# A change to a kernel

A Trainium2 kernel in raw Bass. Each change is traced through the code before it is run; then its result is given, and at the end why.

## The inputs

The reference program's inputs, by name, type and shape:

~~~text
x: float32 [1250, 1024]
src: int32 [40000]
dst: int32 [40000]
L0_gnn_W1: float32 [1024, 1024]
L0_gnn_b1: float32 [1024]
L0_gnn_gamma: float32 [1024]
L0_gnn_beta: float32 [1024]
L0_gnn_W2: float32 [1024, 1024]
L0_gnn_b2: float32 [1024]
L0_mix_Wq: float32 [1024, 1024]
L0_mix_Wk: float32 [1024, 1024]
L0_mix_Wv: float32 [1024, 1024]
L0_mix_proj: float32 [64, 256]
L0_mix_Wo: float32 [1024, 1024]
L0_mix_bo: float32 [1024]
L0_ffn_Wr: float32 [8, 1024]
L0_ffn_W1: float32 [8, 512, 1024]
L0_ffn_W2: float32 [8, 1024, 256]
~~~

## The kernel

This version passes the check below. Parts that the changes do not touch are left out, as marked.

~~~python
from contextlib import ExitStack
import numpy as np
import concourse.bass as bass
from concourse import mybir
F32 = mybir.dt.float32
F32R = mybir.dt.float32r
# ... lines 7 to 12 stand in the diff
N, D = 1250, 1024
T = 125
NT = N // T
KD = D // 128
CW = 418
NP = 3 * CW
# ... lines 19 to 22 left out
NG = NCH // GC
HEADS, DH, FEAT = 16, 64, 256
PAIRS = HEADS // 2
EXP, FF = 8, 256
BN_EPS, LN_EPS, ATT_EPS = 1e-5, 1e-5, 1e-8
COMBOS = ((0, 0), (0, 1), (1, 0))
def slab_steps():
    s = [("H", 1, f) for f in range(KD)] + [("H", 2, f) for f in range(KD)]
    s += [("V", 0), ("K", 0), ("Q", 0)]
# ... lines 32 to 39 stand in the diff
def steps():
    o = [("LNA",)]
    for b in range(NT):
        o.append(("G", b))
# ... lines 44 to 51 left out
    def with_split(key):
        n = SLAB[key] + 1
        return ([("P", n)] if n < len(SLABS) else []) + [key]
# ... lines 55 to 70 left out
    for p in range(PAIRS):
        more = p + 1 < PAIRS
# ... lines 73 to 82 left out
    for f in range(KD):
        o += with_split(("O", f))
        if f:
            o.append(("OT", f - 1))
    o += [("OT", KD - 1), ("LN2",), ("FL", 0)]
    for j in range(NT):
# ... lines 89 to 120 stand in the diff
        small = lambda name, shape, dt=F32: ctx.enter_context(nc.sbuf_tensor(name, shape, dt))
        ident = small("ident", [128, 128])
        onesf = small("onesf", [128, 128])
        zeros = small("zeros", [128, 128], BF16)
# ... lines 125 to 138 left out
        nw = small("nw", [128, 6 * NT])
# ... lines 140 to 143 left out
        rstd = small("rstd", [T, NT])
        bst = small("bst", [128, 3 * 6])
        bmv = small("bmv", [128, 2])
        bsc = small("bsc", [128, 2])
# ... lines 148 to 153 stand in the diff
        BIG = 2 * KD * NP * 4
        big = [at("big_hi", 0, [128, KD, NP], F32R), at("big_lo", BIG // 2, [128, KD, NP], F32R)]
        slab_raw = [at(f"slab_raw{s}", BIG + 4096 * s, [128, KD * 128]) for s in range(2)]
        slab_p = [[at(f"slab_{'hl'[q]}{s}", BIG + 8192 + 8192 * s + 4096 * q, [128, KD, 128], F32R)
                   for q in range(2)] for s in range(2)]
        R = BIG + 24576
# ... lines 160 to 201 left out
        acc = at("acc", R, [T, NT, D])
        gnn_in = [at(f"gnn_in{s}", R + 40960 + 5024 * s, [128, NP]) for s in range(2)]
        otmp = [at(f"otmp{s}", R + 51008 + 5024 * s, [128, NP]) for s in range(2)]
# ... lines 205 to 234 stand in the diff
        oh_ready = [sem(f"oh_ready{j}") for j in range(GC)]
        oh_used = [sem(f"oh_used{j}") for j in range(GC)]
        diag_added = sem("diag_added")
# ... lines 238 to 263 left out
        gnn_landed = [sem(f"gnn_landed{s}") for s in range(2)]
        xr_landed = [sem(f"xr_landed{s}") for s in range(2)]
        ln2_var = sem("ln2_var")
# ... lines 267 to 275 stand in the diff
        dve_done = sem("dve_done")
        wr_zeroed = sem("wr_zeroed")
        wr_hi = sem("wr_hi")
# ... lines 279 to 281 left out
        def chunks(ap):
            return ap.rearrange("p (q c) -> p q c", c=CW)
        def cols(ps, rows_=128):
            return ps[:rows_, :].rearrange("p (q c) -> p q c", c=512)[:, :, :CW]
        def blocks(ps, n, w, rows_):
            return ps[:rows_, :n * 128].rearrange("p (j c) -> p j c", c=128)[:, :, :w]
# ... lines 288 to 293 left out
        def _(sp):
            sp.dma_start(dsti[:, :], dst_cols).then_inc(edges_in, 16)
            sp.dma_start(srci[:, :], src_cols).then_inc(edges_in, 16)
            sp.dma_start(grp_i[:, :], dst_groups).then_inc(edges_in, 16)
# ... lines 298 to 314 left out
            for k in ORDER:
# ... lines 316 to 320 left out
                elif k[0] == "LNB":
                    i = k[1]
                    sp.wait_ge(act_done, ACTED[k])
# ... lines 324 to 328 left out
                    sp.dma_start(xs_d[0].rearrange("f p (j c) -> j p f c", c=128)[i],
                                 x0t[i % 2][:, :].rearrange("p (f c) -> p f c", c=128)
                                 ).then_inc(x0_stored[i % 2], 16)
# ... lines 332 to 337 stand in the diff
                        load_xs(2, 0)
                        load_xs(2, 1)
                    if t + 2 < KD:
                        sp.wait_ge(dve_done, DVED[k])
                        load_xs(layer, t + 2)
                elif k[0] == "P":
                    n = k[1]
                    if n + 2 < len(SLABS):
                        sp.wait_ge(dve_done, DVED[k])
                        sp.dma_start(slab_raw[n % 2][:, :], slabs[n + 2]).then_inc(slab_landed[n % 2], 16)
                elif k[0] == "HT":
                    sp.wait_ge(act_done, ACTED[k])
                    sp.dma_start(xs_d[1][k[1]], hout[:, :]).then_inc(h_stored, 16)
                elif k[0] == "H" and k[1] == 2:
                    f = k[2]
                    sp.wait_ge(act_done, ACTED[k])
# ... lines 354 to 382 left out
                elif k[0] == "AP":
                    if k[1] + 2 < KD:
                        sp.wait_ge(dve_done, DVED[k])
                        sp.dma_start(at_in[k[1] % 2][:, :], at_d[k[1] + 2]).then_inc(at_landed[k[1] % 2], 16)
                elif k[0] == "O":
                    f = k[1]
                    if f + 2 < KD:
                        sp.wait_ge(dve_done, DVED[k])
                        sp.dma_start(gnn_in[f % 2][:, :], gnn_d[f + 2]).then_inc(gnn_landed[f % 2], 16)
                elif k[0] == "OT":
                    f = k[1]
                    if f + 2 < KD:
                        sp.wait_ge(dve_done, DVED[k])
                        sp.dma_start(x_in[f % 2][:, :, :],
                                     x.rearrange("(j p) (f c) -> f p j c", p=T, c=128)[f + 2]
# ... lines 398 to 416 stand in the diff
            pool.memset(onesf[:, :], 1.0).then_inc(memset_done, 1)
            pool.memset(eps[:, :], LN_EPS).then_inc(memset_done, 1)
            pool.memset(adj[:, :, N:NP].bitcast(F32), 0.0).then_inc(memset_done, 1)
            pool.memset(dinv_b[:, N:NP], 0.0).then_inc(memset_done, 1)
# ... lines 421 to 425 left out
            for k in ORDER:
                if k[0] == "G":
# ... lines 428 to 430 left out
                    pool.wait_ge(act_done, ACTED[k])
                    blk = cnt[b % 2][:, T * b:T * b + T]
                    pool.tensor_tensor(blk, blk, ident[:T, :T], ALU.add).then_inc(diag_added, 1)
                elif k[0] == "MP":
                    pool.wait_ge(dve_done, DVED[("XT", 0)])
# ... lines 436 to 440 left out
                elif k[0] == "LNB":
                    i = k[1]
                    pool.wait_ge(act_done, ACTED[k])
                    pool.wait_ge(pe_landed[i % 2], 16 * (i // 2 + 1))
                    if i >= 2:
# ... lines 446 to 451 stand in the diff
            def link(ins):
                links[0] += 1
                ins.then_inc(achain, 1)
                act.wait_ge(achain, links[0])
            def done(k, ins, free=True):
                ins.then_inc(act_done, 1)
            copy = lambda o, i, **kw: act.activation(o, i, ACT.Copy, **kw)
            for k in ORDER:
# ... lines 460 to 462 left out
                if kind in PSUM_KINDS:
                    u, s = FULL[k], slot_of(k)
                    ps = slot[s]
                    if kind not in ("Z", "VA"):
                        act.wait_ge(psum_full, u)
                if kind == "LNA":
                    for i in range(NT):
# ... lines 470 to 473 left out
                        ins = act.activation(xt[i % 2][:, :], dx[:, i, :], ACT.Square, accum_out=vsum[:, i:i + 1])
# ... lines 475 to 567 left out
                elif kind == "QP":
                    act.activation(chunks(qp_p[0][:, k[3], :]), cols(ps), ACT.Relu).then_inc(act_done, 1)
                elif kind == "AT":
# ... lines 571 to 574 left out
                    if p and h == 0:
                        act.wait_ge(dve_done, DVED[("RC", p - 1)])
                    o, a, b = 64 * h, 64 * h, 64 - 64 * h
                    copy(chunks(num[o:o + 64, :]), cols(ps)[a:a + 64])
                    ins = copy(chunks(nrm[o:o + 64, :]), cols(ps)[b:b + 64], bias=ATT_EPS)
                    ins.then_inc(act_done, 1)
                elif kind == "AP":
                    t = k[1]
                    act.wait_ge(at_landed[t % 2], 16 * (t // 2 + 1))
                    copy(big[0][:, t, :], at_in[t % 2][:, :]).then_inc(act_done, 1)
# ... lines 585 to 587 left out
                elif kind == "R":
                    copy(chunks(lgt[:, :]), cols(ps, 2 * EXP)).then_inc(act_done, 1)
                elif kind == "RT":
# ... lines 591 to 613 stand in the diff
            def link(ins):
                links[0] += 1
                ins.then_inc(chain, 1)
                dve.wait_ge(chain, links[0])
            def tt(o, a, b, op):
                return dve.tensor_tensor(o, a, b, op)
            def ts(o, a, s1, op0, s2=None, op1=None):
                return dve.tensor_scalar(o, a, s1, s2, op0, op1) if op1 is not None else \
                    dve.tensor_scalar(o, a, s1, None, op0)
# ... lines 623 to 661 left out
            for k in ORDER:
# ... lines 663 to 794 left out
                elif kind == "OT":
                    f = k[1]
                    dve.wait_ge(psum_full, u)
# ... lines 798 to 800 left out
                elif kind == "LN2":
                    dve.wait_ge(dve_done, DVED[("OT", KD - 1)])
# ... lines 803 to 806 left out
                    ts(nw[:T, 0:NT], l2mv[:, 1:2 * NT:2], LN_EPS, ALU.add).then_inc(ln2_var, 1)
                    dve.wait_ge(ln2_std, 1)
                    dve.wait_ge(ln2_var, 1)
                    link(newton(rstd[:, :], nw[:T, 0:NT], std[:T, :], NT, T, nw[:, NT:3 * NT]))
                elif kind == "FL":
# ... lines 812 to 817 stand in the diff
                    dve.wait_ge(act_done, ACTED[k])
                    dve.wait_ge(const_in, 16 * 4)
                    l_, rk, rt = lg[:, :, :], rank[:, :, :], rtmp[:, :, :]
                    two = lg2[:, :].rearrange("p (j e) -> p j e", e=2 * EXP)
# ... lines 822 to 832 left out
                    m1, m2, df, ex, w1, w2_ = (rsm[:, NT * i:NT * i + NT] for i in range(6))
# ... lines 834 to 837 left out
                    tt(df, m2, m1, ALU.subtract).then_inc(exp_in, 1)
                    dve.wait_ge(exp_out, 1)
                    link(ts(w2_, ex, 1.0, ALU.add))
                    link(dve.reciprocal(w1, w2_))
                    link(tt(w2_, ex, w1, ALU.mult))
# ... lines 843 to 874 stand in the diff
                u = FULL[k] - 1
                if u >= 2:
                    before = UNITS[u - 2]
# ... lines 878 to 885 stand in the diff
                        ten.wait_ge(act_done, ACTED[before])
            def slab_product(k, ps):
                n = SLAB[k]
                ten.wait_ge(dve_done, DVED[("P", n)])
                w = slab_p[n % 2]
                for kt in range(KD):
                    if k[0] == "O" and k[1] == 0:
                        ten.wait_ge(dve_done, DVED[("AP", kt)])
                    for c, (a, b) in enumerate(COMBOS):
                        for q in range(3):
                            mm = ten.matmul(ps[:, 512 * q:512 * q + CW], w[a][:, kt, :],
# ... lines 897 to 900 left out
            for k in ORDER:
# ... lines 902 to 907 left out
                if kind == "G":
# ... lines 909 to 924 left out
                    for to, at_, w in span:
                        mm = ten.matmul(ps[:T, to:to + w], zeros[:T, :T], iota_t[:, at_:at_ + w],
                                        start=False, stop=True, skip_group_check=True)
                    start = end
                elif kind == "GT":
                    b = k[1]
                    ten.wait_ge(diag_added, b + 1)
                    for j in range(NT):
                        mm = ten.transpose(ps[:T, 128 * j:128 * j + T], cnt[b % 2][:, T * j:T * j + T],
                                           ident[:T, :T])
                elif kind == "DB":
                    ten.wait_ge(diag_ready, 1)
                    for j in range(NT):
                        mm = ten.matmul(ps[:, 128 * j:128 * j + T], onesf[:T, :], diag[:, j, :],
                                        start=True, stop=True)
                elif kind == "Z":
                    _, layer, t = k
                    ten.wait_ge(dve_done, DVED[("ZP", layer, t)])
                    for j in range(NT):
                        for a in range(2):
                            for q in range(3):
# ... lines 946 to 960 stand in the diff
                        src_t = htmp[k[1] % 2]
                        ten.wait_ge(act_done, ACTED[("H", 1, k[1])])
                    elif kind == "VT":
                        src_t = vt
                        ten.wait_ge(act_done, ACTED[("V", k[1])])
                    else:
                        src_t = otmp[k[1] % 2]
                        ten.wait_ge(dve_done, DVED[("O", k[1])])
                    for j in range(NT):
                        mm = ten.transpose(ps[:T, 128 * j:128 * j + 128], src_t[:, T * j:T * j + T], ident[:, :])
                elif kind in ("XT", "FT"):
# ... lines 972 to 975 left out
                    else:
                        src_t = flat[i % 2]
                        ten.wait_ge(dve_done, DVED[("FL", i)])
                    for j in range(KD):
                        mm = ten.transpose(ps[:, 128 * j:128 * j + T], src_t[:, 128 * j:128 * j + 128],
# ... lines 981 to 1017 left out
                elif kind == "AT":
                    p, h = k[1], k[2]
                    ten.wait_ge(dve_done, DVED[("S", p)])
                    ten.wait_ge(dve_done, DVED[("QP", p, h, 1)])
                    for f in range(2):
                        for c, (a, b) in enumerate(COMBOS):
                            for q in range(3):
                                mm = ten.matmul(ps[:, 512 * q:512 * q + CW], s_p[a][:, h, f, :],
                                                qp_p[b][:, f, CW * q:CW * q + CW],
                                                start=(f == 0 and c == 0), stop=(f == 1 and c == 2))
                elif kind == "R":
                    ten.wait_ge(dve_done, DVED[("FT", NT - 1)])
                    for kt in range(KD):
                        for a in range(2):
                            for q in range(3):
                                mm = ten.matmul(ps[:, 512 * q:512 * q + CW],
                                                wr_p[a][:, 2 * EXP * kt:2 * EXP * kt + 128],
                                                big[a][:, kt, CW * q:CW * q + CW],
                                                start=(kt == 0 and a == 0), stop=(kt == KD - 1 and a == 1))
                elif kind == "RT":
                    ten.wait_ge(act_done, ACTED[("R",)])
# ... lines 1039 to 1058 stand in the diff
    ang = (pos * div).astype(np.float32)
    return np.stack([np.sin(ang), np.cos(ang)], axis=-1).reshape(N, D).astype(np.float32)
def kernel(x, src, dst, L0_gnn_W1, L0_gnn_b1, L0_gnn_gamma, L0_gnn_beta, L0_gnn_W2, L0_gnn_b2,
# ... lines 1062 to 1065 left out
    def columns(w):
        return np.asarray(w).reshape(KD, 128, KD, 128).transpose(2, 1, 0, 3).reshape(KD, 128, D)
    by_name = {("H", 1): columns(L0_gnn_W1), ("H", 2): columns(L0_gnn_W2), "V": columns(L0_mix_Wv),
# ... lines 1069 to 1077 stand in the diff
    arrays = {
        "x": f(x),
        "src_cols": f(src).reshape(NCH, CH).T, "dst_cols": f(dst).reshape(NCH, CH).T,
# ... lines 1081 to 1088 left out
        "group_no": np.concatenate([
            np.stack([np.arange(NG) + 1, NG - np.arange(NG)], axis=1),
            np.tile(np.arange(NT) * T, (NG, 1)), np.tile(np.arange(NT) * T + T, (NG, 1))], axis=1
        ).astype(np.float32),
# ... lines 1093 to 1104 stand in the diff
~~~

## The check

Each version is built for the chip and then run in the instruction-level simulator with its race detector on. The run must end, and the outputs must be finite and agree with the reference within bounds. A version can fail by a data race, a semaphore race, a deadlock, NaN or inf, wrong values, a read of memory that it has not written, or a refusal by the build. The simulator fills memory that was never written with NaN and refuses most reads of bytes that still belong to an earlier tile. The race detector takes semaphore waits and drains, with what follows from them, as order. Queue order serves between TensorE's matmuls and transposes, except in the row-tile case below; on another engine it does not order a compute instruction's write after an earlier compute instruction's read, whatever the distance. It also counts as data races, when nothing orders them, two engines on one PSUM bank and 32-partition quadrant, reads included; two matmuls from different row tiles of one tiling mode into one bank and quadrant; and two Pool instructions in which different Q7 cores both read or both write the same 16 partitions, the cores being counted from each operand's start partition. A wait on an engine's compute instruction covers its earlier compute instructions. Most reads of SBUF or PSUM bytes last written under another tensor's name are refused, padding included.

## Change 1, to the kernel above

~~~diff
--- before.py
+++ after.py
@@ -7,6 +7,7 @@
 BF16 = mybir.dt.bfloat16
 F16 = mybir.dt.float16
 I32 = mybir.dt.int32
+U32 = mybir.dt.uint32
 ALU = mybir.AluOpType
 ACT = mybir.ActivationFunctionType
 AX = mybir.AxisListType
@@ -32,8 +33,6 @@
     for p in range(1, PAIRS):
         s += [("K", p), ("Q", p), ("V", p)]
     s += [("O", f) for f in range(KD)]
-    for e in range(EXP):
-        s += [("GA", e, 0), ("VA", e, 0), ("GA", e, 1), ("VA", e, 1)]
     return s
 SLABS = slab_steps()
 SLAB = {k: n for n, k in enumerate(SLABS)}
@@ -89,32 +88,51 @@
         if j + 1 < NT:
             o.append(("FL", j + 1))
         o.append(("FT", j))
-    o += [("R",), ("RT",), ("W2P", 0)]
-    for e in range(EXP):
-        o += with_split(("GA", e, 0))
-        if e:
-            o += [("OUT", e - 1, j) for j in range(NT)] + [("W2P", e)]
-        for key in (("VA", e, 0), ("GA", e, 1), ("VA", e, 1)):
-            o += with_split(key)
-    o += [("OUT", EXP - 1, j) for j in range(NT)]
+    o += [("R",), ("RT",), ("PX",)]
     return o
 ORDER = steps()
 PSUM_KINDS = {"G", "GT", "DB", "Z", "H", "HT", "XT", "V", "VT", "K", "Q", "KK", "QP", "AT",
-              "O", "OT", "FT", "R", "RT", "S", "GA", "VA", "OUT"}
-ACT_KINDS = PSUM_KINDS - {"O", "OT", "OUT"} | {"P", "ZP", "KC", "AP", "W2P", "LNB", "MP"}
+              "O", "OT", "FT", "R", "RT", "PX", "S"}
+ACT_KINDS = PSUM_KINDS - {"O", "OT", "PX"} | {"P", "ZP", "KC", "AP", "LNB", "MP"}
 DVE_KINDS = {"ZP", "Z", "P", "XT", "VT", "K", "Q", "KK", "S", "QP", "RC", "AP", "O", "OT",
-             "FL", "FT", "RT", "W2P", "MP", "VA", "OUT"}
-def numbered(kinds):
-    return {k: n + 1 for n, k in enumerate(k for k in ORDER if k[0] in kinds)}
+             "FL", "FT", "RT", "PX", "MP"}
+def numbered(kinds, order=ORDER):
+    return {k: n + 1 for n, k in enumerate(k for k in order if k[0] in kinds)}
 FULL = numbered(PSUM_KINDS)
 ACTED = numbered(ACT_KINDS)
 DVED = numbered(DVE_KINDS)
 def slot_of(key):
     return (FULL[key] - 1) % 2
-def freed(key):
-    return (FULL[key] - 1) // 2 + 1
-def build(nc, x, src_cols, dst_cols, dst_groups, slabs, w2, wr, proj, feat_rows, consts, group_no, tie,
-          iota, pe, out):
+RT_ = 105
+NRT = 4
+CAP = NRT * RT_
+ROUNDS = -(-N // CAP)
+HALVES = FF // 128
+WS = 2 * HALVES
+NWS = EXP * WS
+def round_steps():
+    o = [("WP", 0), ("WP", 1), ("LS", 0), ("LS", 1), ("W2P", 0)] + [("XE", 0, i) for i in range(NRT)]
+    for e in range(EXP):
+        for n, key in enumerate((("GA", e, 0), ("VA", e, 0), ("GA", e, 1), ("VA", e, 1))):
+            m = WS * e + n + 2
+            o += [("WP", m)] if m < NWS else []
+            o.append(key)
+            if e + 1 < EXP and n >= 2:
+                o.append(("XE", e + 1, n - 2))
+        if e + 1 < EXP:
+            o += [("XE", e + 1, i) for i in range(2, NRT)] + [("W2P", e + 1)]
+        o += [("LS", e + 2)] if e + 2 < EXP else []
+        o += [("OUT", e, i) for i in range(NRT)]
+    return o
+ROUND = round_steps()
+WIDE = numbered({"XE", "OUT"}, ROUND)
+NARROW = numbered({"GA", "VA"}, ROUND)
+R_FULL = numbered({"XE", "OUT", "GA", "VA", "LS"}, ROUND)
+R_ACT = numbered({"WP", "W2P", "XE", "GA", "VA", "OUT"}, ROUND)
+R_DVE = numbered({"WP", "W2P", "XE", "VA", "LS"}, ROUND)
+WIDE_KEYS, NARROW_KEYS = list(WIDE), list(NARROW)
+def build(nc, x, src_cols, dst_cols, dst_groups, slabs, w1, w2, wr, proj, feat_rows, consts, group_no, tie,
+          iota, pe, blank, before, places, tokens, out):
     ctx = ExitStack()
     with ctx:
         sem = lambda name: ctx.enter_context(nc.semaphore(name))
@@ -148,6 +166,12 @@
         l2st = small("l2st", [T, 2 * 6])
         l2mv = small("l2mv", [T, 2 * NT])
         rw = small("rw", [T, NT * EXP])
+        place_no = small("place_no", [RT_, NRT])
+        token = [small(f"token{s}", [RT_, NRT], U32) for s in range(3)]
+        share = [small(f"share{s}", [RT_, NRT]) for s in range(3)]
+        ls_a = small("ls_a", [RT_, NRT])
+        ls_b = small("ls_b", [RT_, NRT])
+        rounds_n = small("rounds_n", [1, 1], I32)
         base = (nc.sbuf_base + 31) // 32 * 32
         def at(name, off, shape, dt=F32):
             return nc.alloc_sbuf_tensor_at(name, shape, dt, offset=base + off)
@@ -205,30 +229,51 @@
         x_in = [at(f"x_in{s}", R + 61056 + 5120 * s, [T, NT, 128]) for s in range(2)]
         at_in = [at(f"at_in{s}", R + 71296 + 5024 * s, [128, NP]) for s in range(2)]
         flat = [at(f"flat{s}", R + 40960 + 4096 * s, [T, D]) for s in range(2)]
-        a_p = [at(f"a_{'hl'[q]}", R + 40960 + 10048 * q, [128, 2, NP], F32R) for q in range(2)]
-        sil = at("sil", R + 61056, [128, NP])
-        actt = at("actt", R + 66080, [128, NP])
-        w2_raw = at("w2_raw", R + 71104, [128, 2, D])
-        w2_p = [at(f"w2_{'hl'[q]}", R + 79296 + 8192 * q, [128, 2, D], F32R) for q in range(2)]
         lg = at("lg", R + 61056, [T, NT, EXP])
-        lgt = at("lgt", R + 40960, [2 * EXP, NP])
-        lg2 = at("lg2", R + 45984, [T, NT * 2 * EXP])
+        lgt = at("lgt", R + 71680, [2 * EXP, NP])
+        lg2 = at("lg2", R + 76800, [T, NT * 2 * EXP])
         cmp_gt = at("cmp_gt", R + 61376, [T, NT, EXP * EXP])
         cmp_ge = at("cmp_ge", R + 66080, [T, NT, EXP * EXP])
         tie_t = at("tie_t", R + 95680, [T, EXP * EXP])
         rank = at("rank", R + 95936, [T, NT, EXP])
         rsm = at("rsm", R + 96256, [T, 8 * NT])
         rtmp = at("rtmp", R + 96576, [T, NT, EXP])
+        xe_p = [[at(f"xe_{'hl'[q]}{s}", 26880 * s + 13440 * q, [128, KD, CAP], F32R) for q in range(2)]
+                for s in range(2)]
+        ws_p = [[at(f"ws_{'hl'[q]}{s}", 53760 + 8192 * s + 4096 * q, [128, KD, 128], F32R)
+                 for q in range(2)] for s in range(3)]
+        pos = at("pos", 78336, [T, NT * EXP])
+        rec = at("rec", 78656, [T, NT, EXP, 6], BF16)
+        ws_raw = [at(f"ws_raw{s}", BIG + 4096 * s, [128, KD * 128]) for s in range(4)]
+        w2_raw = at("w2_raw", BIG + 16384, [128, 2, D])
+        xg = [at(f"xg{s}", R + 16384 * s, [RT_, NRT, D]) for s in range(2)]
+        y = [at(f"y{i}", R + 32768 + 4096 * i, [RT_, D]) for i in range(NRT)]
+        w2_p = [[at(f"w2_{'hl'[q]}{s}", R + 49152 + 16384 * s + 8192 * q, [128, 2, D], F32R)
+                 for q in range(2)] for s in range(2)]
+        a_p = [at(f"a_{'hl'[q]}", R + 81920 + 3360 * q, [128, 2, CAP], F32R) for q in range(2)]
+        sil = at("sil", R + 88640, [128, CAP])
+        actt = at("actt", R + 90336, [128, CAP])
+        hit = at("hit", R + 92032, [T, NT, CAP], BF16)
+        place_iota = at("place_iota", R + 100448, [T, CAP], F16)
+        before_t = at("before_t", R + 101312, [T, 2 * T], F16)
+        sel = at("sel", R + 101824, [T, NT * EXP], F16)
+        tok_t = at("tok_t", R + 97280, [T, NT, 3])
         slot = [ctx.enter_context(nc.psum_tensor(f"slot{s}", [128, 1536], F32)) for s in range(2)]
         kvb = ctx.enter_context(nc.psum_tensor("kvb", [128, 512], F32))
+        lsb = ctx.enter_context(nc.psum_tensor("lsb", [128, 512], F32))
+        wide = [ps_[:, 0:1024] for ps_ in slot]
+        narrow = [slot[0][:, 1024:1024 + CAP], slot[1][:, 1024:1024 + CAP], kvb[:, :CAP]]
         xn_d = nc.dram_tensor("xn_d", [N, D], F32, kind="Internal").ap()
         xs_d = [nc.dram_tensor(f"xs_d{i}", [KD, T, NT * 128], F32, kind="Internal").ap() for i in range(2)]
         gnn_d = nc.dram_tensor("gnn_d", [KD, 128, NP], F32, kind="Internal").ap()
         at_d = nc.dram_tensor("at_d", [KD, 128, NP], F32, kind="Internal").ap()
+        flat_d = nc.dram_tensor("flat_d", [N + CAP, D], F32, kind="Internal").ap()
         const_in = sem("const_in")
         edges_in = sem("edges_in")
         memset_done = sem("memset_done")
         chain = sem("chain")
+        round_chain = sem("round_chain")
+        sel_ready = sem("sel_ready")
         bounds_ready = sem("bounds_ready")
         keys_ready = sem("keys_ready")
         keys_max = sem("keys_max")
@@ -267,9 +312,22 @@
         ln2_std = sem("ln2_std")
         exp_in = sem("exp_in")
         exp_out = sem("exp_out")
+        blanks_in = sem("blanks_in")
+        lists_in = sem("lists_in")
+        flat_stored = [sem(f"flat_stored{s}") for s in range(2)]
+        x2_stored = sem("x2_stored")
+        rounds_ready = sem("rounds_ready")
+        ws_landed = [sem(f"ws_landed{s}") for s in range(4)]
         w2_landed = sem("w2_landed")
+        hits_ready = sem("hits_ready")
+        gathered = [sem(f"gathered{s}") for s in range(2)]
         act_made = sem("act_made")
-        out_stored = sem("out_stored")
+        sp_passed = sem("sp_passed")
+        pool_passed = sem("pool_passed")
+        added = sem("added")
+        expert_full = sem("expert_full")
+        expert_act = sem("expert_act")
+        expert_dve = sem("expert_dve")
         psum_full = sem("psum_full")
         slot_free = [sem(f"slot_free{s}") for s in range(2)]
         act_done = sem("act_done")
@@ -332,6 +390,8 @@
                 elif k[0] == "DEG":
                     load_xs(1, 0)
                     load_xs(1, 1)
+                    sp.dma_start(flat_d[N:N + CAP, :], blank).then_inc(blanks_in, 16)
+                    sp.dma_start(out[N:N + CAP, :], blank).then_inc(blanks_in, 16)
                 elif k[0] == "ZP":
                     _, layer, t = k
                     if layer == 2 and t == 0:
@@ -398,19 +458,36 @@
                                      ).then_inc(xr_landed[f % 2], 16)
                     if f == KD - 1:
                         sp.wait_ge(dve_done, DVED[k])
-                        sp.dma_start(w2_raw[:, :, :].rearrange("p a c -> p (a c)"), w2[0]).then_inc(w2_landed, 16)
                         sp.dma_start(tie_t[:, :], tie).then_inc(const_in, 16)
-                elif k[0] == "W2P":
-                    e = k[1]
-                    if e + 1 < EXP:
-                        sp.wait_ge(dve_done, DVED[k])
-                        sp.dma_start(w2_raw[:, :, :].rearrange("p a c -> p (a c)"), w2[e + 1]
-                                     ).then_inc(w2_landed, 16)
-                elif k[0] == "OUT" and k[1] == EXP - 1:
-                    j = k[2]
+                        sp.dma_start(place_iota[:, :], iota[:, 0:CAP]).then_inc(lists_in, 16)
+                        sp.dma_start(before_t[:, :], before).then_inc(lists_in, 16)
+                        sp.dma_start(place_no[:, :], places).then_inc(lists_in, 16)
+                        sp.dma_start(tok_t[:, :, :].rearrange("p j c -> p (j c)"), tokens).then_inc(lists_in, 16)
+                        for j in range(NT):
+                            sp.dma_start(out[T * j:T * j + T, :], acc[:, j, :]).then_inc(x2_stored, 16)
+                elif k[0] == "FL":
+                    j = k[1]
                     sp.wait_ge(dve_done, DVED[k])
-                    sp.dma_start(out[T * j:T * j + T, :], acc[:, j, :]).then_inc(out_stored, 16)
-            sp.wait_ge(out_stored, 16 * NT)
+                    sp.dma_start(flat_d[T * j:T * j + T, :], flat[j % 2][:, :]).then_inc(flat_stored[j % 2], 16)
+            sp.wait_ge(rounds_ready, 1)
+            rounds = sp.value_load(rounds_n[0:1, 0:1], min_val=1, max_val=ROUNDS)
+            with sp.Fori(0, rounds) as r:
+                def load_ws(m):
+                    sp.dma_start(ws_raw[m % 4][:, :], w1[m]).then_inc(ws_landed[m % 4], 16)
+                def load_w2(e):
+                    sp.dma_start(w2_raw[:, :, :].rearrange("p a c -> p (a c)"), w2[e]).then_inc(w2_landed, 16)
+                for m in range(4):
+                    load_ws(m)
+                load_w2(0)
+                for k in ROUND:
+                    if k[0] == "WP" and k[1] + 4 < NWS:
+                        sp.wait_ge(expert_dve, r * len(R_DVE) + R_DVE[k])
+                        load_ws(k[1] + 4)
+                    elif k[0] == "W2P" and k[1] + 1 < EXP:
+                        sp.wait_ge(expert_dve, r * len(R_DVE) + R_DVE[k])
+                        load_w2(k[1] + 1)
+                sp.wait_ge(expert_dve, (r + 1) * len(R_DVE))
+                sp.sem_inc(sp_passed, 1)
         @block.gpsimd
         def _(pool):
             pool.memset(zeros[:, :], 0.0).then_inc(memset_done, 1)
@@ -446,6 +523,35 @@
                         pool.wait_ge(x0_stored[i % 2], 16 * (i // 2))
                     pool.tensor_tensor(x0t[i % 2][:, :], xn[i % 2][:, :], pet[i % 2][:, :], ALU.add
                                        ).then_inc(x0_ready, 1)
+            pool.wait_ge(blanks_in, 32)
+            pool.wait_ge(x2_stored, 16 * NT)
+            for s in range(2):
+                pool.wait_ge(flat_stored[s], 16 * NT // 2)
+            pool.wait_ge(rounds_ready, 1)
+            rounds = pool.value_load(rounds_n[0:1, 0:1], min_val=1, max_val=ROUNDS)
+            with pool.Fori(0, rounds) as r:
+                def gather(e):
+                    pool.wait_ge(expert_dve, r * len(R_DVE) + R_DVE[("LS", e)])
+                    if e >= 2:
+                        pool.wait_ge(expert_full, r * len(R_FULL) + R_FULL[("XE", e - 2, NRT - 1)])
+                    pool.sem_inc(pool_passed, 1)
+                    for i in range(NRT):
+                        pool.indirect_dma_start(xg[e % 2][:, i, :], None, flat_d,
+                                                bass.IndirectOffsetOnAxis(ap=token[e % 3][:, i:i + 1], axis=0)
+                                                ).then_inc(gathered[e % 2], 16)
+                gather(0)
+                gather(1)
+                for e in range(EXP):
+                    if e + 2 < EXP:
+                        gather(e + 2)
+                    if e:
+                        pool.wait_ge(added, r * (16 * NRT * EXP) + 16 * NRT * e)
+                    for i in range(NRT):
+                        pool.wait_ge(expert_act, r * len(R_ACT) + R_ACT[("OUT", e, i)])
+                        pool.sem_inc(pool_passed, 1)
+                        pool.indirect_dma_start(out, bass.IndirectOffsetOnAxis(ap=token[e % 3][:, i:i + 1], axis=0),
+                                                y[i][:, :], None, compute_op=ALU.add).then_inc(added, 16)
+                pool.wait_ge(added, (r + 1) * (16 * NRT * EXP))
         @block.scalar
         def _(act):
             links = [0]
@@ -591,23 +697,53 @@
                     copy(lg2[:, :], ps[:T, :NT * 2 * EXP]).then_inc(act_done, 1)
                     act.wait_ge(exp_in, 1)
                     act.activation(rsm[:, 3 * NT:4 * NT], rsm[:, 2 * NT:3 * NT], ACT.Exp).then_inc(exp_out, 1)
-                elif kind == "W2P":
-                    e = k[1]
-                    act.wait_ge(w2_landed, 16 * (e + 1))
-                    if e:
-                        act.wait_ge(psum_full, FULL[("OUT", e - 1, NT - 1)])
-                    copy(w2_p[0][:, :, :], w2_raw[:, :, :]).then_inc(act_done, 1)
-                elif kind == "GA":
-                    e, t = k[1], k[2]
-                    if e == 0 and t == 0:
-                        act.wait_ge(dve_done, DVED[("RT",)])
-                    elif 2 * e + t:
-                        act.wait_ge(act_made, 2 * e + t)
-                    act.activation(chunks(sil[:, :]), cols(ps), ACT.Silu).then_inc(act_done, 1)
-                elif kind == "VA":
-                    e, t = k[1], k[2]
-                    act.wait_ge(act_made, 2 * e + t + 1)
-                    copy(a_p[0][:, t, :], actt[:, :]).then_inc(act_done, 1)
+            act.wait_ge(rounds_ready, 1)
+            rounds = act.value_load(rounds_n[0:1, 0:1], min_val=1, max_val=ROUNDS)
+            with act.Fori(0, rounds) as r:
+                def full(k):
+                    act.wait_ge(expert_full, r * len(R_FULL) + R_FULL[k])
+                for k in ROUND:
+                    kind = k[0]
+                    if kind == "WP":
+                        m = k[1]
+                        act.wait_ge(ws_landed[m % 4], r * (16 * NWS // 4) + 16 * (m // 4 + 1))
+                        if m >= 3:
+                            full(NARROW_KEYS[m - 3])
+                        copy(ws_p[m % 3][0][:, :, :], ws_raw[m % 4][:, :].rearrange("p (k c) -> p k c", c=128)
+                             ).then_inc(expert_act, 1)
+                    elif kind == "W2P":
+                        e = k[1]
+                        act.wait_ge(w2_landed, r * (16 * EXP) + 16 * (e + 1))
+                        if e >= 2:
+                            full(("OUT", e - 2, NRT - 1))
+                        copy(w2_p[e % 2][0][:, :, :], w2_raw[:, :, :]).then_inc(expert_act, 1)
+                    elif kind == "XE":
+                        e, i = k[1:]
+                        full(k)
+                        copy(xe_p[e % 2][0][:, :, RT_ * i:RT_ * i + RT_],
+                             blocks(wide[(WIDE[k] - 1) % 2], KD, RT_, 128)).then_inc(expert_act, 1)
+                    elif kind == "GA":
+                        n = 2 * k[1] + k[2]
+                        full(k)
+                        if n:
+                            act.wait_ge(act_made, r * (2 * EXP) + n)
+                        act.activation(sil[:, :], narrow[(NARROW[k] - 1) % 3], ACT.Silu
+                                       ).then_inc(expert_act, 1)
+                    elif kind == "VA":
+                        e, t = k[1:]
+                        n = 2 * e + t
+                        act.wait_ge(act_made, r * (2 * EXP) + n + 1)
+                        if e and t == 0:
+                            full(("OUT", e - 1, NRT - 1))
+                        copy(a_p[0][:, t, :], actt[:, :]).then_inc(expert_act, 1)
+                    elif kind == "OUT":
+                        e, i = k[1:]
+                        full(k)
+                        if e:
+                            act.wait_ge(added, r * (16 * NRT * EXP) + 16 * NRT * e)
+                        copy(y[i][:, :], wide[(WIDE[k] - 1) % 2][:RT_, :], scale=share[e % 3][:, i:i + 1]
+                             ).then_inc(expert_act, 1)
+                act.wait_ge(added, (r + 1) * (16 * NRT * EXP))
         @block.vector
         def _(dve):
             links = [0]
@@ -812,6 +948,7 @@
                     j = k[1]
                     if j >= 2:
                         dve.wait_ge(psum_full, FULL[("FT", j - 2)])
+                        dve.wait_ge(flat_stored[j % 2], 16 * (j // 2))
                     ts(flat[j % 2][:, :], acc[:, j, :], l2mv[:, 2 * j:2 * j + 1], ALU.subtract,
                        rstd[:, j:j + 1], ALU.mult).then_inc(dve_done, 1)
                 elif kind == "RT":
@@ -843,32 +980,94 @@
                     bc = lambda a: a.unsqueeze(2).to_broadcast([T, NT, EXP])
                     rw3 = rw[:, :].rearrange("p (j e) -> p j e", e=EXP)
                     ts(rt, rk, 1.0, ALU.is_equal)
+                    ts(sel[:, :], rk.rearrange("p j e -> p (j e)"), 1.5, ALU.is_lt).then_inc(sel_ready, 1)
                     link(ts(rw3, rk, 0.0, ALU.is_equal))
                     tt(rt, rt, bc(w2_), ALU.mult)
                     link(tt(rw3, rw3, bc(w1), ALU.mult))
                     tt(rw3, rw3, rt, ALU.add).then_inc(dve_done, 1)
-                elif kind == "W2P":
-                    dve.wait_ge(act_done, ACTED[k])
-                    tt(w2_p[1][:, :, :], w2_raw[:, :, :], w2_p[0][:, :, :].bitcast(F32), ALU.subtract
-                       ).then_inc(dve_done, 1)
-                elif kind == "VA":
-                    e, t = k[1], k[2]
+                elif kind == "PX":
                     dve.wait_ge(psum_full, u)
-                    dve.wait_ge(act_done, ACTED[("GA", e, t)])
-                    tt(chunks(actt[:, :]), cols(ps), chunks(sil[:, :]), ALU.mult).then_inc(act_made, 1)
-                    dve.wait_ge(act_done, ACTED[k])
-                    tt(a_p[1][:, t, :], actt[:, :], a_p[0][:, t, :].bitcast(F32), ALU.subtract
-                       ).then_inc(dve_done, 1)
-                elif kind == "OUT":
-                    e, j = k[1], k[2]
-                    dve.wait_ge(psum_full, u)
-                    if e:
-                        dve.wait_ge(dve_done, DVED[("OUT", e - 1, j)])
-                    else:
-                        dve.wait_ge(dve_done, DVED[("RT",)])
-                    dve.scalar_tensor_tensor(out=acc[:, j, :], in0=ps[:T, :D],
-                                             scalar=rw[:, j * EXP + e:j * EXP + e + 1],
-                                             in1=acc[:, j, :], op0=ALU.mult, op1=ALU.add).then_inc(dve_done, 1)
+                    rt = rtmp[:, :, :].rearrange("p j e -> p (j e)")
+                    link(ts(rt, rank[:, :, :].rearrange("p j e -> p (j e)"), 1.5, ALU.is_gt,
+                            float(4 * CAP * ROUNDS), ALU.mult))
+                    tt(pos[:, :], rt, ps[:T, 0:NT * EXP], ALU.add)
+                    longest, more = nw[0:1, 0:1], nw[0:1, 1:2]
+                    link(dve.tensor_reduce(longest, ps[0:1, 512:512 + EXP], AX.X, ALU.max))
+                    link(ts(more, longest, float(CAP), ALU.is_gt, 1.0, ALU.add))
+                    for n in range(2, ROUNDS):
+                        link(dve.scalar_tensor_tensor(out=more, in0=longest, scalar=float(CAP * n), in1=more,
+                                                      op0=ALU.is_gt, op1=ALU.add))
+                    dve.tensor_copy(rounds_n[:, :], more).then_inc(rounds_ready, 1)
+                    r3 = rec[:, :, :, :].rearrange("p j e c -> p (j e) c")
+                    for c in range(3):
+                        dve.tensor_copy(rec[:, :, :, c], tok_t[:, :, c:c + 1].to_broadcast([T, NT, EXP]))
+                    link(dve.tensor_copy(r3[:, :, 3], rw[:, :]))
+                    link(tt(rt, rw[:, :], r3[:, :, 3], ALU.subtract))
+                    link(dve.tensor_copy(r3[:, :, 4], rt))
+                    link(tt(rt, rt, r3[:, :, 4], ALU.subtract))
+                    dve.tensor_copy(r3[:, :, 5], rt).then_inc(dve_done, 1)
+            dve.wait_ge(rounds_ready, 1)
+            dve.wait_ge(dve_done, DVED[("PX",)])
+            rounds = dve.value_load(rounds_n[0:1, 0:1], min_val=1, max_val=ROUNDS)
+            with dve.Fori(0, rounds) as r:
+                r_links = [0]
+                LINKS = 7 * EXP + 1
+                def r_link(ins):
+                    r_links[0] += 1
+                    ins.then_inc(round_chain, 1)
+                    dve.wait_ge(round_chain, r * LINKS + r_links[0])
+                def acted(k):
+                    dve.wait_ge(expert_act, r * len(R_ACT) + R_ACT[k])
+                for k in ROUND:
+                    kind = k[0]
+                    if kind == "WP":
+                        m = k[1]
+                        acted(k)
+                        tt(ws_p[m % 3][1][:, :, :].rearrange("p k c -> p (k c)"), ws_raw[m % 4][:, :],
+                           ws_p[m % 3][0][:, :, :].bitcast(F32).rearrange("p k c -> p (k c)"), ALU.subtract
+                           ).then_inc(expert_dve, 1)
+                    elif kind == "W2P":
+                        p_ = w2_p[k[1] % 2]
+                        acted(k)
+                        tt(p_[1][:, :, :], w2_raw[:, :, :], p_[0][:, :, :].bitcast(F32), ALU.subtract
+                           ).then_inc(expert_dve, 1)
+                    elif kind == "LS":
+                        e = k[1]
+                        if e:
+                            dve.wait_ge(expert_full, r * len(R_FULL) + R_FULL[("LS", e - 1)])
+                        for j in range(NT):
+                            c = EXP * j + e
+                            ins = ts(hit[:, j, :], place_iota[:, :], pos[:, c:c + 1], ALU.is_equal)
+                        ins.then_inc(hits_ready, 1)
+                        dve.wait_ge(expert_full, r * len(R_FULL) + R_FULL[k])
+                        got = lsb[:RT_, 0:8 * NRT].rearrange("p (i c) -> p i c", c=8)
+                        r_link(ts(ls_a[:, :], got[:, :, 0], -1.0, ALU.mult, 1.0, ALU.add))
+                        r_link(tt(ls_a[:, :], ls_a[:, :], place_no[:, :], ALU.mult))
+                        r_link(tt(ls_a[:, :], ls_a[:, :], got[:, :, 1], ALU.add))
+                        r_link(dve.scalar_tensor_tensor(out=ls_a[:, :], in0=got[:, :, 2], scalar=float(T),
+                                                        in1=ls_a[:, :], op0=ALU.mult, op1=ALU.add))
+                        r_link(dve.tensor_copy(ls_b[:, :], got[:, :, 5]))
+                        r_link(tt(ls_b[:, :], ls_b[:, :], got[:, :, 4], ALU.add))
+                        r_link(tt(share[e % 3][:, :], ls_b[:, :], got[:, :, 3], ALU.add))
+                        dve.tensor_copy(token[e % 3][:, :], ls_a[:, :]).then_inc(expert_dve, 1)
+                    elif kind == "XE":
+                        e, i = k[1:]
+                        acted(k)
+                        at_ = slice(RT_ * i, RT_ * i + RT_)
+                        tt(xe_p[e % 2][1][:, :, at_], blocks(wide[(WIDE[k] - 1) % 2], KD, RT_, 128),
+                           xe_p[e % 2][0][:, :, at_].bitcast(F32), ALU.subtract).then_inc(expert_dve, 1)
+                    elif kind == "VA":
+                        e, t = k[1:]
+                        n = 2 * e + t
+                        dve.wait_ge(expert_full, r * len(R_FULL) + R_FULL[k])
+                        acted(("GA", e, t))
+                        tt(actt[:, :], narrow[(NARROW[k] - 1) % 3], sil[:, :], ALU.mult
+                           ).then_inc(act_made, 1)
+                        acted(k)
+                        tt(a_p[1][:, t, :], actt[:, :], a_p[0][:, t, :].bitcast(F32), ALU.subtract
+                           ).then_inc(expert_dve, 1)
+                r_link(ts(pos[:, :], pos[:, :], float(CAP), ALU.subtract))
+                dve.wait_ge(added, (r + 1) * (16 * NRT * EXP))
         @block.tensor
         def _(ten):
             def free_slot(k):
@@ -878,8 +1077,6 @@
                     if before[0] in LAST_READER_DVE:
                         if before[0] == "Z":
                             ten.wait_ge(z_scaled, (before[1] - 1) * KD + before[2] + 1)
-                        elif before[0] == "VA":
-                            ten.wait_ge(act_made, 2 * before[1] + before[2] + 1)
                         else:
                             ten.wait_ge(dve_done, DVED[before])
                     else:
@@ -946,15 +1143,13 @@
                                 mm = ten.matmul(ps[:, 512 * q:512 * q + CW], xs_p[t % 2][a][:, j, :],
                                                 adj[:, j, CW * q:CW * q + CW],
                                                 start=(j == 0 and a == 0), stop=(j == NT - 1 and a == 1))
-                elif kind in ("H", "V", "K", "Q", "O", "GA", "VA"):
+                elif kind in ("H", "V", "K", "Q", "O"):
                     if kind == "H" and k[2] == 0:
                         ten.wait_ge(dve_done, DVED[("Z", k[1], KD - 1)])
                     if kind == "Q" and k[1] == 0:
                         ten.wait_ge(dve_done, DVED[("MP",)])
                     if kind == "V" and k[1] == 0:
                         ten.wait_ge(dve_done, DVED[("XT", NT - 1)])
-                    if kind == "GA" and k[1] == 0 and k[2] == 0:
-                        ten.wait_ge(dve_done, DVED[("FT", NT - 1)])
                     mm = slab_product(k, ps)
                 elif kind in ("HT", "VT", "OT"):
                     if kind == "HT":
@@ -1039,20 +1234,89 @@
                     for j in range(NT):
                         mm = ten.transpose(ps[:T, 2 * EXP * j:2 * EXP * j + 2 * EXP], lgt[:, T * j:T * j + T],
                                            ident[:2 * EXP, :2 * EXP])
-                elif kind == "OUT":
-                    e, j = k[1], k[2]
-                    if j == 0:
-                        ten.wait_ge(dve_done, DVED[("VA", e, 1)])
-                        ten.wait_ge(dve_done, DVED[("W2P", e)])
-                    for f in range(2):
-                        for c, (a, b) in enumerate(COMBOS):
-                            for q in range(2):
-                                mm = ten.matmul(ps[:T, 512 * q:512 * q + 512], a_p[a][:, f, T * j:T * j + T],
-                                                w2_p[b][:, f, 512 * q:512 * q + 512],
-                                                start=(f == 0 and c == 0), stop=(f == 1 and c == 2))
+                elif kind == "PX":
+                    ten.wait_ge(sel_ready, 1)
+                    ten.wait_ge(lists_in, 16 * 4)
+                    ten.matmul(ps[:T, 0:NT * EXP], before_t[:, 0:T], sel[:, :], start=True, stop=False,
+                               skip_group_check=True)
+                    for j in range(NT - 1):
+                        ten.matmul(ps[:T, EXP * (j + 1):NT * EXP].rearrange("p (j e) -> p j e", e=EXP),
+                                   before_t[:, T:],
+                                   sel[:, EXP * j:EXP * j + EXP].unsqueeze(1).to_broadcast([T, NT - 1 - j, EXP]),
+                                   start=False, stop=(j == NT - 2), skip_group_check=True)
+                    for j in range(NT):
+                        mm = ten.matmul(ps[:T, 512:512 + EXP], before_t[:, T:], sel[:, EXP * j:EXP * j + EXP],
+                                        start=(j == 0), stop=(j == NT - 1))
                 mm.then_inc(psum_full, 1)
+            ten.wait_ge(rounds_ready, 1)
+            ten.wait_ge(dve_done, DVED[("PX",)])
+            rounds = ten.value_load(rounds_n[0:1, 0:1], min_val=1, max_val=ROUNDS)
+            with ten.Fori(0, rounds) as r:
+                def dved(k):
+                    ten.wait_ge(expert_dve, r * len(R_DVE) + R_DVE[k])
+                def acted(k):
+                    ten.wait_ge(expert_act, r * len(R_ACT) + R_ACT[k])
+                for k in ROUND:
+                    kind = k[0]
+                    if kind in ("XE", "OUT"):
+                        n = WIDE[k] - 1
+                        ps = wide[n % 2]
+                        if n >= 2:
+                            before_ = WIDE_KEYS[n - 2]
+                            (dved if before_[0] == "XE" else acted)(before_)
+                    if kind == "LS":
+                        e = k[1]
+                        ten.wait_ge(hits_ready, r * EXP + e + 1)
+                        if e:
+                            dved(("LS", e - 1))
+                        for j in range(NT):
+                            for i in range(NRT):
+                                mm = ten.matmul(lsb[:RT_, 8 * i:8 * i + 6], hit[:, j, RT_ * i:RT_ * i + RT_],
+                                                rec[:, j, e, :], start=(j == 0 and i == 0), stop=(j == NT - 1),
+                                                skip_group_check=True)
+                    elif kind == "XE":
+                        e, i = k[1:]
+                        if i == 0:
+                            ten.wait_ge(gathered[e % 2], r * (16 * NRT * EXP // 2) + 16 * NRT * (e // 2 + 1))
+                        for j in range(KD):
+                            mm = ten.transpose(ps[:, 128 * j:128 * j + RT_], xg[e % 2][:, i, 128 * j:128 * j + 128],
+                                               ident[:RT_, :RT_])
+                    elif kind in ("GA", "VA"):
+                        m = NARROW[k] - 1
+                        ps = narrow[m % 3]
+                        if m >= 3:
+                            before_ = NARROW_KEYS[m - 3]
+                            if before_[0] == "GA":
+                                acted(before_)
+                            else:
+                                ten.wait_ge(act_made, r * (2 * EXP) + 2 * before_[1] + before_[2] + 1)
+                        dved(("WP", m))
+                        if kind == "GA" and k[2] == 0:
+                            dved(("XE", k[1], NRT - 1))
+                        w, xe = ws_p[m % 3], xe_p[k[1] % 2]
+                        for kt in range(KD):
+                            for c, (a, b) in enumerate(COMBOS):
+                                mm = ten.matmul(ps, w[a][:, kt, :], xe[b][:, kt, :],
+                                                start=(kt == 0 and c == 0), stop=(kt == KD - 1 and c == 2))
+                    elif kind == "OUT":
+                        e, i = k[1:]
+                        if i == 0:
+                            dved(("VA", e, 1))
+                            dved(("W2P", e))
+                        for f in range(HALVES):
+                            for c, (a, b) in enumerate(COMBOS):
+                                for q in range(2):
+                                    mm = ten.matmul(ps[:RT_, 512 * q:512 * q + 512],
+                                                    a_p[a][:, f, RT_ * i:RT_ * i + RT_],
+                                                    w2_p[e % 2][b][:, f, 512 * q:512 * q + 512],
+                                                    start=(f == 0 and c == 0), stop=(f == 1 and c == 2))
+                    else:
+                        continue
+                    mm.then_inc(expert_full, 1)
+                ten.wait_ge(expert_act, (r + 1) * len(R_ACT))
+                ten.wait_ge(expert_dve, (r + 1) * len(R_DVE))
 UNITS = [k for k in ORDER if k[0] in PSUM_KINDS]
-LAST_READER_DVE = {"Z", "XT", "FT", "VT", "K", "Q", "KK", "QP", "S", "O", "OT", "VA", "OUT"}
+LAST_READER_DVE = {"Z", "XT", "FT", "VT", "K", "Q", "KK", "QP", "S", "O", "OT", "PX"}
 def encoding():
     pos = np.arange(N, dtype=np.float32)[:, None]
     div = np.exp(np.arange(0, D, 2, dtype=np.float32) * np.float32(-np.log(10000.0) / D)).astype(np.float32)
@@ -1069,9 +1333,8 @@
                "K": columns(L0_mix_Wk), "Q": columns(L0_mix_Wq), "O": columns(L0_mix_Wo)}
     w1 = np.asarray(L0_ffn_W1).reshape(EXP, 2, 2, 128, KD, 128).transpose(0, 1, 2, 5, 4, 3)
     w1 = w1.reshape(EXP, 2, 2, 128, D)
+    w1 = np.stack([w1[key[1], int(key[0] == "GA"), key[2]] for key in NARROW_KEYS])
     def slab(key):
-        if key[0] in ("GA", "VA"):
-            return w1[key[1], int(key[0] == "GA"), key[2]]
         return by_name[key[:2] if key[0] == "H" else key[0]][key[-1]]
     f = np.asarray
     as_cols = lambda v: f(v).reshape(KD, 128).T
@@ -1093,12 +1356,18 @@
         "tie": np.tile(np.tril(np.ones((EXP, EXP), np.float32), -1).reshape(1, -1), (T, 1)),
         "iota": np.tile(np.arange(N, dtype=np.float16)[None], (T, 1)),
         "pe": encoding(),
+        "w1": w1,
+        "blank": np.zeros((CAP, D), np.float32),
+        "before": np.concatenate([np.triu(np.ones((T, T)), 1), np.ones((T, T))], axis=1).astype(np.float16),
+        "places": (N + np.arange(CAP)).reshape(NRT, RT_).T.astype(np.float32),
+        "tokens": np.stack([np.ones((T, NT)), np.tile(np.arange(T)[:, None], (1, NT)),
+                            np.tile(np.arange(NT), (T, 1))], axis=2).reshape(T, NT * 3).astype(np.float32),
     }
     arrays = {k: np.ascontiguousarray(v) for k, v in arrays.items()}
     nc = bacc.Bacc("TRN2", target_bir_lowering=False, num_devices=1)
     args = {k: nc.dram_tensor(k + "_dram", v.shape, mybir.dt.from_np(v.dtype), kind="ExternalInput").ap()
             for k, v in arrays.items()}
-    out = nc.dram_tensor("out_dram", (N, D), F32, kind="ExternalOutput").ap()
+    out = nc.dram_tensor("out_dram", (N + CAP, D), F32, kind="ExternalOutput").ap()
     build(nc, **args, out=out)
     r = run_bass_kernel_spmd(nc, [{k + "_dram": v for k, v in arrays.items()}], core_ids=[0])
-    return r.results[0]["out_dram"]
+    return r.results[0]["out_dram"][:N]
~~~

### Trace

1. Hunks in order.
 - U32 is added. The GA/VA slabs leave `slab_steps`, and the expert units leave ORDER for `("PX",)`.
 - The unit tables lose GA, VA, W2P and OUT. ROUND is added, with RT_=105, CAP=420, ROUNDS=3, NWS=32, and its own counters.
 - Small tensors: `place_no`, three `token`, three `share`, `ls_a`, `ls_b`, `rounds_n`.
 - Overlays: `xe_p`, `ws_p`, `pos`, `rec` over big; `ws_raw`, `w2_raw` over the slab area; `xg`, `y`, `w2_p`, `a_p`, `sil`, `actt`, `hit`, lists over R. `lgt` and `lg2` move.
 - PSUM: `lsb` is new; `wide` and `narrow` are views of the slots and `kvb`. DRAM: `flat_d`.
 - Many semaphores are added.
 - SP: blank rows, list loads, x2 and flat stores, a weight loop.
 - Pool: gathers and accumulating scatters.
 - DVE, PE: PX; ACT, DVE, PE: a runtime loop over ROUND.
 - Host: `w1`, `before`, `places`, `tokens`, and `out` with 1670 rows.

2. Banks. Two slots of three banks, `kvb` and `lsb` make eight, the number that the Trainium skill gives per partition. `wide` takes banks 0 and 1 of a slot; `narrow` takes bank 2 or `kvb`. XE, OUT, GA/VA and LS therefore use disjoint banks, with reuse at distance 2 or 3, and 1 for LS, guarded by `dved`, `acted` or `act_made`.

3. PX arithmetic. The first matmul covers columns 0:80 with start. Later ones add into columns 8(j+1):80, so each block receives the counts of the earlier blocks. Columns 512:520 hold totals. `more` becomes 1 + (longest > 420) + (longest > 840), at most 3. Unselected places start at 5040 or above and drop 420 a round, never reaching 0..419. PX's slot predecessor is R, read by ACT, and the `act_done` branch waits for it. Values are sound.

4. LS accumulation: does one start for four column groups suffice? `start=(j == 0 and i == 0)` clears the bank's written bits for all four quadrants of 105 rows; i=1..3 then overwrite at j=0 and add afterwards. That is the idiom the Trainium skill gives for groups sharing a bank. Record fields up to 124 are exact in bf16. The row is `(1-got0)*place_no + p + 125*j`, at most 1669, within 1670 rows.

5. Overlays. `xe_p` ends at 53760, `ws_p` at 78336, `pos` at 78656, `rec` at 79616, below 80256. `rounds_ready` follows the PX matmuls, hence R's reads of big. `xg` and `y` cover acc and flat: Pool waits `x2_stored` 160 and both `flat_stored` at 80. `w2_p` covers lg, lgt, lg2 and cmp; DVE's reads of lg, lg2 and cmp and PE's reads of lgt precede `rounds_ready`. `hit` covers rank, rtmp and tok_t; DVE waits `DVED[("PX",)]` first. The base under R+101984 depends on lines left out, so no byte total is possible.

6. Loop counts. `expert_dve` takes 32+8+32+16+8 = 96 per round, as R_DVE numbers them. `ws_landed` gets 128 per semaphore per round, matching `16 * NWS // 4`. `LINKS` is 7*8+1 = 57, matching seven links per LS and one final. `added` gets 512 per round; each expert's 64 are complete before the next expert's scatter. `load_ws(m+4)` follows DVE's WP m, so each slot has one load in flight.

7. `hit`, `ls_a`, `lsb` reuse. LS e waits `R_FULL[("LS", e - 1)]` before rewriting `hit`. PE's LS e waits `dved(("LS", e - 1))`, so both the `lsb` reads and the token copy out of `ls_a` precede DVE's next wait on `expert_full`. These reuses are ordered.

8. `share[e % 3]` is written by LS e+3 and read by ACT's OUT e. Before LS 3, DVE has passed `acted(("VA", 1, 1))`, later on ACT than OUT 0,3. That covers share.

9. `token[e % 3]` has two readers: gather e and scatter e, the latter through `IndirectOffsetOnAxis(ap=token[e % 3][:, i:i + 1], axis=0)` into `out`. What holds LS e+3 back? For e=0, ROUND's body of expert 1, its WP units left out, reads GA 1,0; VA 1,0; GA 1,1; XE 2,0; VA 1,1; XE 2,1; XE 2,2; XE 2,3; W2P 2; LS 3; then OUT 1. LS 3 writes `token[0]`.

10. Candidates for an order with scatter 0:
 - DVE waits for `added` only after all of ROUND.
 - ACT waits for `added` 64 in OUT 1,0, which comes after everything LS 3 needs from ACT.
 - ACT's VA 1,0 and W2P 2 wait `full(("OUT", 0, NRT - 1))`, the PE product, not the scatter.
 - PE's XE 2 waits `gathered[0]` at 128, which comes from gather(2). In Pool's iteration 0, `gather(e + 2)` stands before the scatter of expert 0, so that wait does not cover that scatter.
 - PE's LS 3 waits `hits_ready` and DVE's LS 2, nothing from Pool.

11. Could Pool's own waits give the order? Scatter 0,i waits `R_ACT[("OUT", 0, i)]` and is then issued; nobody on the path to LS 3 waits for it. `pool_passed` is incremented but never waited for. Gather(3) waits for LS 3, but Pool reaches it after issuing scatter 0; that orders gather 3 after the write, not the write after scatter 0's read. If Pool lags, DVE overwrites `token[0]` with expert 3's rows while scatter 0 still needs expert 0's.

12. Is that certain? The same pair recurs for e=0..4 in every round, and at least one round always runs. Timing may leave the values right, yet the accesses remain unordered on every schedule. Whether the offsets are read by the Pool instruction or by its DMA does not matter: neither is ordered with DVE here.

13. Remaining places. `xg` reuse waits `R_FULL[("XE", e - 2, NRT - 1)]`. `y` reuse waits `added`. Scatters of one expert hit distinct rows: tokens are distinct, and an empty place goes to its own row N+place. Both round ends wait enough for `ws_p`, `w2_p` and PSUM. No cycle of waits appears: LS e+3 needs nothing from Pool.

14. Weighing. Layout, counts and arithmetic hold as far as printed. The first fault expected is the unordered pair of DVE's LS 3 write of `token[0]` and the read of it by scatter 0, independent of timing. The forecast is a data race.

Verdict before the run: it fails with a data race (chance of passing: 8 in 100).

### Result

The version failed with a data race.

~~~text
RaceCondition: Single-core race (core 0)
WRITE(rtmp_141) without proper synchronization with prior op READ(rtmp_141) which is DVE instruction #1239, but this WRITE is only synchronized with DVE instructions through #1238.
Prior Instruction I-4552 : DVE TensorTensor wait:S[chain]>=143 out=[dt.float32@rw_set:[[80, 125], [1, 80]]] in=[dt.float32@rw_set:[[80, 125], [1, 80]], dt.float32@rtmp_141_set:[[80, 125], [1, 80]]] op=AluOpType.add  update:S[dve_done]++1
Current Instruction I-4554 : DVE TensorScalarPtr wait:S[psum_full]>=268 out=[dt.float32@rtmp_141_set:[[80, 125], [1, 80]]] in=[dt.float32@rank_139_set:[[80, 125], [1, 80]], 1.5, 5040] op0=AluOpType.is_gt reverse0=False op1=AluOpType.mult reverse1=False apply_transpose=False is_tensor_scalar_addr=False is_scalar_tensor_tensor=False is_tensor_tensor_scan=False negate_second_output=False  update:S[chain]++1
~~~

## Trying a fix

The message names DVE against itself: I-4552 (#1239) is RT's closing add, reading `rtmp` and raising `dve_done`; I-4554 is PX's first `ts`, rewriting it with order only through #1238. PX waits for `psum_full`>=268, but PE's PX needs `sel_ready`, raised before that add. The change's PX `rt` line set it off; PX must wait for RT's `dve_done`.
The same slip, a write unordered after an earlier read, stands twice more. With weights two ahead, VA e,1 waits for a WP placed before VA e,0, so nothing covers VA e,0's closing read of `actt`; a DVE wait on `expert_dve` does. LS e+3 rewrites `token` unordered with scatter e, as steps 9 to 11 found; waiting on `added` before the copy orders it without more memory.

~~~diff
--- before.py
+++ after.py
@@ -988,4 +988,5 @@
                 elif kind == "PX":
                     dve.wait_ge(psum_full, u)
+                    dve.wait_ge(dve_done, DVED[("RT",)])
                     rt = rtmp[:, :, :].rearrange("p j e -> p (j e)")
                     link(ts(rt, rank[:, :, :].rearrange("p j e -> p (j e)"), 1.5, ALU.is_gt,
@@ -1050,4 +1051,6 @@
                         r_link(tt(ls_b[:, :], ls_b[:, :], got[:, :, 4], ALU.add))
                         r_link(tt(share[e % 3][:, :], ls_b[:, :], got[:, :, 3], ALU.add))
+                        if e >= 3:
+                            dve.wait_ge(added, r * (16 * NRT * EXP) + 16 * NRT * (e - 2))
                         dve.tensor_copy(token[e % 3][:, :], ls_a[:, :]).then_inc(expert_dve, 1)
                     elif kind == "XE":
@@ -1062,4 +1065,5 @@
                         dve.wait_ge(expert_full, r * len(R_FULL) + R_FULL[k])
                         acted(("GA", e, t))
+                        dve.wait_ge(expert_dve, r * len(R_DVE) + (R_DVE[k] - 1))
                         tt(actt[:, :], narrow[(NARROW[k] - 1) % 3], sil[:, :], ALU.mult
                            ).then_inc(act_made, 1)
~~~

RT's increment covers #1239 before PX writes. The `expert_dve` wait counts only earlier DVE increments, so it cannot block for good. For LS 3, `added` reaches 64 from scatter 0, which needs OUT 0 and LS 2, both earlier; each later LS waits likewise. No bytes or counter totals change. The remaining risk is a further fault that the first one hid, in the runtime loop or the accumulating scatters, so a pass is likely but open. Chance of passing: 72 in 100.

The patched version passed the check.

The check found no race or other failure in the patched version, which was not run on a chip. The patch cures the reported fault. No run tested the `actt` and `token` waits alone, so no run shows either to be necessary. The first also counts increments after VA e,0's; `R_DVE[("VA", e, 0)]` would do for VA e,1. The second gives up overlap of scatter e with the `token` copy of LS e+3; four `token` tiles could spare it.

## Why change 1 failed

The deciding rule is the checker's: on an engine other than TensorE, queue order does not order a compute instruction's write after an earlier compute instruction's read. Before the change no PX rewrote `rtmp`, and the first OUT units waited for `DVED[("RT",)]`.

On a chip the harm is unclear: the Trainium skill's VectorE page calls for a wait on a same-engine read after a write, but its strict FIFO queue makes harm unlikely here.

The trace in hindsight. The outcome was reached by a wrong cause. False is step 14: "The first fault expected is the unordered pair of DVE's LS 3 write of `token[0]` and the read of it by scatter 0"; the first reported was in PX, on `rtmp`. Step 3 tested PX's arithmetic but never its first write against RT's last read. Step 2's "use disjoint banks" is too broad: XE and OUT share the banks of `wide`, and the guards at distance 2 order that reuse.

Steps 9 to 12 found a second missing order, which no run reported. In the patched version the `if e >= 3` wait needs `added` at 64 for LS 3 in the first round, scatter 0's whole count. The trace also missed the unordered rewrite of `actt` by VA e,1, likewise reported by no run.

Step 13's "LS e+3 needs nothing from Pool" is also false: XE e+2 stands before LS e+3 on PE and DVE, and PE's XE e+2 waits for gather e+2. No cycle follows, because every unit that Pool waits for up to that gather stands earlier in ROUND.

To carry over. When an added unit on an engine other than TensorE rewrites a scratch buffer, check that waits or a drain order the write after every earlier read, the engine's own included; a wait on PE helps only if PE was itself ordered after that read, not merely after an earlier increment such as `sel_ready`.
